# A change to a kernel

A Trainium2 kernel in Tile for eight cores. Each change is traced through the code before it is run; then its result is given, and at the end why.

## The inputs

From the reference program:

~~~python
kernel_name = 'mk_macaron_d2_jaxref_r4_cdb059'
~~~

The reference program's inputs, by name, type and shape, before any split over the cores:

~~~text
L0_attn_emb: bfloat16 [8, 512, 256]
L0_attn_W1: bfloat16 [256, 256]
L0_attn_W2: bfloat16 [256, 256]
L0_attn_W3: bfloat16 [256, 256]
L0_attn_Wo: bfloat16 [256, 256]
L0_ffn_gate_w: bfloat16 [2, 256]
L0_ffn_w1: bfloat16 [2, 256, 1024]
L0_ffn_b1: bfloat16 [2, 1024]
L0_ffn_w2: bfloat16 [2, 1024, 256]
L0_ffn_b2: bfloat16 [2, 256]
L0_ffn_sw1: bfloat16 [256, 1024]
L0_ffn_sb1: bfloat16 [1024]
L0_ffn_sw2: bfloat16 [1024, 256]
L0_ffn_sb2: bfloat16 [256]
L1_attn_Wq: bfloat16 [256, 1024]
L1_attn_Wk: bfloat16 [256, 256]
L1_attn_Wv: bfloat16 [256, 256]
L1_attn_Wo: bfloat16 [1024, 256]
L1_ffn_w_gate: bfloat16 [704, 256]
L1_ffn_w_up: bfloat16 [704, 256]
L1_ffn_w_down: bfloat16 [256, 704]
~~~

## The kernel

This version passes the check below.

~~~python
import math
import numpy as np
import ml_dtypes
import concourse.bass as bass
import concourse.tile as tile
from concourse import mybir
BF = mybir.dt.bfloat16
F32 = mybir.dt.float32
U16 = mybir.dt.uint16
U32 = mybir.dt.uint32
I32 = mybir.dt.int32
ALU = mybir.AluOpType
ACTF = mybir.ActivationFunctionType
AX = mybir.AxisListType
ALL = ("core_a", "core_b", "hbm")
def input_shard_spec():
    return {
        "L0_attn_emb": (ALL, None, None),
        "L1_ffn_w_down": (ALL, None),
    }
def _consts():
    ident = np.eye(128, dtype=np.float32)
    r0 = np.zeros((128, 128), np.float32)
    for i in range(0, 128, 2):
        r0[i + 1, i] = -1.0
        r0[i, i + 1] = 1.0
    r1 = np.zeros((128, 128), np.float32)
    for h in range(0, 128, 64):
        for i in range(32):
            r1[h + i + 32, h + i] = -1.0
            r1[h + i, h + i + 32] = 1.0
    mats = np.concatenate([ident, r0, r1], axis=1).astype(ml_dtypes.bfloat16)
    inv0 = (1.0 / 10000.0 ** (np.arange(0, 32, 2, dtype=np.float32) / np.float32(32))).astype(np.float32)
    t0 = (np.arange(64)[None, :] * 8 + np.arange(8)[:, None]).astype(np.float32)
    f0 = np.repeat(inv0, 2)[:, None, None] * t0[None]
    f0 = np.tile(f0.reshape(32, 512), (4, 1)).astype(np.float32)
    inv1 = (1.0 / 10000.0 ** (np.arange(0, 64, 2, dtype=np.float32) / np.float32(64))).astype(np.float32)
    f1 = np.concatenate([inv1, inv1])[:, None] * np.arange(512, dtype=np.float32)[None]
    f1 = np.tile(f1, (2, 1)).astype(np.float32)
    tabs = np.concatenate([np.cos(f0), np.sin(f0), np.cos(f1), np.sin(f1)], axis=1).astype(ml_dtypes.bfloat16)
    return mats, tabs
class K:
    pass
def kernel(tc: tile.TileContext, ins: dict, outs: list) -> None:
    nc = tc.nc
    from contextlib import ExitStack
    with ExitStack() as ctx:
        _build(ctx, tc, nc, ins, outs)
def _build(ctx, tc, nc, ins, outs):
    P = 128
    out = outs[0]
    cst = ctx.enter_context(tc.tile_pool(name="cst", bufs=1))
    wk = ctx.enter_context(tc.tile_pool(name="wk", bufs=2))
    sm = ctx.enter_context(tc.tile_pool(name="sm", bufs=4))
    ps = ctx.enter_context(tc.psum_pool(name="ps", bufs=1))
    def big():
        return ps.tile([P, 2, 512], F32, name="big", tag="big", bufs=2)
    def acc(tag="acc"):
        return ps.tile([P, 512], F32, name=tag, tag=tag, bufs=2)
    def trp(cols, tag="acc"):
        return ps.tile([P, cols], BF, name=tag + "t", tag=tag, bufs=2)
    mats_np, tabs_np = _consts()
    mats_d = nc.inline_tensor(mats_np, name="c_mats")
    tabs_d = nc.inline_tensor(tabs_np, name="c_tabs")
    pid = nc.sync.partition_id()
    blk = tc.block(schedule_with_timeline_sim=True)
    blk.__enter__()
    xb16 = cst.tile([P, 4, 256], BF, name="xb16")
    xv = ins["L0_attn_emb"][0, :, :].rearrange("(t p) e -> p t e", p=P)
    nc.sync.dma_start(xb16[:, 0:2, :], xv[:, 0:2, :])
    gw = cst.tile([P, 2, 256], BF, name="gw")
    nc.scalar.dma_start(gw[:], ins["L0_ffn_gate_w"][:, :].partition_broadcast(P))
    mats = cst.tile([P, 384], BF, name="mats")
    nc.scalar.dma_start(mats[:], mats_d[:, :])
    ident = mats[:, 0:128]
    nc.sync.dma_start(xb16[:, 2:4, :], xv[:, 2:4, :])
    bias_r = cst.tile([24, 128], BF, name="bias_r")
    nc.scalar.dma_start(bias_r[0:16, :], ins["L0_ffn_b1"][:, :].rearrange("e (j p) -> (e j) p", p=P))
    nc.scalar.dma_start(bias_r[16:24, :], ins["L0_ffn_sb1"][:].rearrange("(j p) -> j p", p=P))
    b2r = cst.tile([3, 256], BF, name="b2r")
    nc.scalar.dma_start(b2r[0:2, :], ins["L0_ffn_b2"][:, :])
    nc.scalar.dma_start(b2r[2:3, :], ins["L0_ffn_sb2"][:].rearrange("(o n) -> o n", o=1))
    w1 = []
    w2 = []
    for e in range(3):
        a = cst.tile([P, 2, 1024], BF, name=f"w1_{e}")
        b = cst.tile([P, 8, 256], BF, name=f"w2_{e}")
        src1 = ins["L0_ffn_sw1"][:, :] if e == 2 else ins["L0_ffn_w1"][e, :, :]
        src2 = ins["L0_ffn_sw2"][:, :] if e == 2 else ins["L0_ffn_w2"][e, :, :]
        w1.append((a, src1))
        w2.append((b, src2))
    for e in (2, 0, 1):
        nc.sync.dma_start(w1[e][0][:], w1[e][1].rearrange("(k p) n -> p k n", p=P))
        nc.sync.dma_start(w2[e][0][:], w2[e][1].rearrange("(j p) n -> p j n", p=P))
    w1 = [a for a, _ in w1]
    w2 = [a for a, _ in w2]
    gu_raw = cst.tile([88, 2, 256], BF, name="gu_raw")
    for i, nm in enumerate(("L1_ffn_w_gate", "L1_ffn_w_up")):
        v = ins[nm][:, :].rearrange("(b j) k -> j b k", j=16)
        for jj in range(2):
            nc.sync.dma_start(
                gu_raw[jj * 44 : (jj + 1) * 44, i, :], v[bass.ds(pid * 2 + jj, 1), :, :].rearrange("o b k -> (o b) k")
            )
    dn_raw = cst.tile([32, 704], BF, name="dn_raw")
    nc.sync.dma_start(dn_raw[:], ins["L1_ffn_w_down"][:, :])
    tabs = cst.tile([P, 4, 512], BF, name="tabs")
    nc.sync.dma_start(tabs[:], tabs_d[:, :].rearrange("p (a f) -> p a f", a=4))
    wa_raw = cst.tile([P, 4, 2, 256], BF, name="wa_raw")
    for i, nm in enumerate(("L0_attn_W1", "L0_attn_W2", "L0_attn_W3", "L0_attn_Wo")):
        nc.sync.dma_start(wa_raw[:, i, :, :], ins[nm][:, :].rearrange("(m p) e -> p m e", p=P))
    wq_raw = cst.tile([P, 2, 1024], BF, name="wq_raw")
    nc.sync.dma_start(wq_raw[:], ins["L1_attn_Wq"][:, :].rearrange("(k p) n -> p k n", p=P))
    wkv = cst.tile([P, 2, 2, 256], BF, name="wkv")
    nc.sync.dma_start(wkv[:, :, 0, :], ins["L1_attn_Wk"][:, :].rearrange("(k p) n -> p k n", p=P))
    nc.sync.dma_start(wkv[:, :, 1, :], ins["L1_attn_Wv"][:, :].rearrange("(k p) n -> p k n", p=P))
    wo1 = cst.tile([P, 8, 256], BF, name="wo1")
    nc.sync.dma_start(wo1[:], ins["L1_attn_Wo"][:, :].rearrange("(c p) n -> p c n", p=P))
    X = [cst.tile([P, 256], F32, name=f"X{t}") for t in range(4)]
    mhalf = cst.tile([P, 2], F32, name="mhalf")
    nc.gpsimd.memset(mhalf[:], -0.5)
    ones = cst.tile([P, 128], BF, name="ones")
    nc.vector.memset(ones[:], 1.0)
    gd = cst.tile([P, 256], F32, name="gd")
    nc.vector.tensor_sub(gd[:], gw[:, 1, :], gw[:, 0, :])
    bt = trp(32)
    nc.tensor.transpose(bt[:, 0:24], bias_r[:], ident[0:24, 0:24])
    bias = cst.tile([P, 24], F32, name="bias")
    nc.vector.tensor_copy(bias[:], bt[:, 0:24])
    wq = cst.tile([P, 2, 1024], BF, name="wq")
    wo_pm = cst.tile([P, 2, 256], BF, name="wo_pm")
    def ln_stats(src):
        st = sm.tile([P, 6], F32, name="st")
        nc.vector.bn_stats(st[:], src)
        mv = sm.tile([P, 2], F32, name="mv")
        nc.vector.bn_aggr(mv[:], st[:])
        ve = sm.tile([P, 1], F32, name="ve")
        nc.gpsimd.tensor_scalar(ve[:], mv[:, 1:2], 1e-5, None, ALU.add)
        rs = sm.tile([P, 1], F32, name="rs")
        nc.gpsimd.tensor_tensor(rs[:], ve[:], mhalf[:, 0:1], ALU.pow)
        return mv, rs
    def normed(src, dst, mv, rs, act=False):
        if act:
            nb = sm.tile([P, 1], F32, name="nb")
            nc.vector.scalar_tensor_tensor(nb[:], mv[:, 0:1], -1.0, rs[:], ALU.mult, ALU.mult)
            nc.scalar.activation(dst, src, ACTF.Identity, bias=nb[:], scale=rs[:])
            return
        nc.vector.tensor_scalar(dst, src, mv[:, 0:1], rs[:], ALU.subtract, ALU.mult)
    flip = [0]
    def evac(dst, src):
        flip[0] ^= 1
        if flip[0]:
            nc.vector.tensor_copy(dst, src)
        else:
            nc.scalar.copy(dst, src)
    den = cst.tile([P, 96], F32, name="den")
    flags = cst.tile([P, 8, 2], BF, name="flags")
    def guard_send():
        lo = sm.tile([P, 96], F32, name="lo", bufs=1)
        nc.vector.tensor_scalar(lo[:], den[:], 1e-30, None, ALU.is_gt)
        ok = sm.tile([P, 96], BF, name="okb", bufs=1)
        nc.vector.scalar_tensor_tensor(ok[:], den[:], 1e30, lo[:], ALU.is_lt, ALU.mult)
        okm = sm.tile([P, 1], F32, name="okm", bufs=1)
        nc.vector.tensor_reduce(okm[:], ok[:], axis=AX.X, op=ALU.min)
        bad = sm.tile([P, 2], BF, name="bad", bufs=1)
        nc.vector.tensor_scalar(bad[:], okm[:].to_broadcast([P, 2]), -1.0, 1.0, ALU.mult, ALU.add)
        a = acc()
        nc.tensor.matmul(a[:, 0:2], lhsT=ones[:], rhs=bad[:], start=True, stop=True)
        fl = sm.tile([P, 2], BF, name="fl", bufs=1)
        nc.vector.tensor_copy(fl[:], a[:, 0:2])
        with tc.collective(replica_groups=[list(range(8))], shared_outs=[flags[:]], sems=1) as cc:
            (recv,) = cc.sems
            inc = cc.remote_dma_broadcast_einops(flags[:], fl[:], remote_sem=recv, repeat="R p f -> S p R f")
            cc.wait_inc(recv, inc, acquire=[flags[:]])
    def guard_value():
        m = sm.tile([1, 1], I32, name="anybad", bufs=1)
        nc.vector.tensor_reduce(m[:], flags[0:1, :, :], axis=AX.XY, op=ALU.max)
        return nc.values_load(m[0:1, 0:1], min_val=0, max_val=128)
    def true_max_exp(dst, lhsT, rhs, scale):
        sp = big()
        nc.tensor.matmul(sp[:, 0, :], lhsT=lhsT, rhs=rhs, start=True, stop=True)
        mx = sm.tile([P, 1], F32, name="mx")
        nc.vector.tensor_reduce(mx[:], sp[:, 0, :], axis=AX.X, op=ALU.max)
        nm = sm.tile([P, 1], F32, name="nm")
        nc.vector.tensor_scalar(nm[:], mx[:], -scale, None, ALU.mult)
        e = wk.tile([P, 512], BF, name="esafe", tag="A")
        nc.scalar.activation(e[:], sp[:, 0, :], ACTF.Exp, bias=nm[:], scale=scale)
        tp = trp(512)
        for kt in range(4):
            nc.tensor.transpose(tp[:, kt * 128 : (kt + 1) * 128], e[:, kt * 128 : (kt + 1) * 128], ident)
        nc.scalar.copy(dst, tp[:].rearrange("p (k q) -> p k q", k=4))
    def ffn0_prep(tiles, hold, first):
        nt = len(tiles)
        xT = wk.tile([P, 3, 2, nt * 128], BF, name=f"xT{nt}")
        hold.append(xT)
        src = [xb16[:, t, :] if first else X[t][:] for t in tiles]
        lns = [ln_stats(s) for s in src]
        yield 1.5
        for q in range(nt):
            mv, rs = lns[q]
            xn = wk.tile([P, 3, 256], BF, name="xn3")
            junk = wk.tile([P, 256], F32, name="junk", bufs=1)
            g = sm.tile([P, 1], F32, name="g")
            nc.vector.scalar_tensor_tensor(
                junk[:], src[q], mv[:, 0:1], gd[:], ALU.subtract, ALU.mult, accum_out=g[:]
            )
            m1 = sm.tile([P, 1], F32, name="m1")
            nc.vector.tensor_scalar(m1[:], g[:], 0.0, None, ALU.is_gt)
            normed(src[q], xn[:, 2, :], mv, rs)
            nc.vector.tensor_scalar(xn[:, 1, :], xn[:, 2, :], m1[:], None, ALU.mult)
            nc.vector.tensor_sub(xn[:, 0, :], xn[:, 2, :], xn[:, 1, :])
            yield 1.0
            tp = trp(768, "fa" if first else "acc")
            for e in (2, 1, 0):
                for k in range(2):
                    nc.tensor.transpose(
                        tp[:, (e * 2 + k) * 128 : (e * 2 + k + 1) * 128], xn[:, e, k * 128 : (k + 1) * 128], ident
                    )
            tv = tp[:].rearrange("p (e k t) -> p e k t", e=3, k=2)
            nc.scalar.copy(xT[:, 2, :, q * 128 : (q + 1) * 128], tv[:, 2, :, :])
            nc.vector.tensor_copy(xT[:, 0:2, :, q * 128 : (q + 1) * 128], tv[:, 0:2, :, :])
            yield 0.5
    def ffn0_main(tiles, hold, first, dve):
        xT = hold[0]
        nt = len(tiles)
        ac = acc("fa" if first else "acc")
        nc.tensor.matmul(
            ac[:, 0 : nt * 256],
            lhsT=ones[0:3, :],
            rhs=b2r[:, :].unsqueeze(1).to_broadcast([3, nt, 256]),
            start=True,
            stop=False,
        )
        todo = []
        def second(item):
            n, e, j, hT = item
            for q in range(nt):
                nc.tensor.matmul(
                    ac[:, q * 256 : (q + 1) * 256],
                    lhsT=hT[:, q * 128 : (q + 1) * 128],
                    rhs=w2[e][:, j, :],
                    start=False,
                    stop=(n == 23 and q == nt - 1),
                )
        n = 0
        for e in (2, 0, 1):
            for jp in range(4):
                hp = big()
                for ji in range(2):
                    j = jp * 2 + ji
                    for k in range(2):
                        nc.tensor.matmul(
                            hp[:, ji, 0 : nt * 128],
                            lhsT=w1[e][:, k, j * 128 : (j + 1) * 128],
                            rhs=xT[:, e, k, :],
                            start=(k == 0),
                            stop=(k == 1),
                        )
                    hT = wk.tile([P, nt * 128], BF, name=f"hT{nt}", bufs=6)
                    bc = bias[:, e * 8 + j : e * 8 + j + 1]
                    if n % dve != dve - 1:
                        nc.scalar.activation(hT[:], hp[:, ji, 0 : nt * 128], ACTF.Relu, bias=bc)
                    else:
                        nc.vector.tensor_scalar(hT[:], hp[:, ji, 0 : nt * 128], bc, 0.0, ALU.add, ALU.max)
                    todo.append((n, e, j, hT))
                    n += 1
                    if len(todo) > (3 if nt == 2 else 4):
                        second(todo.pop(0))
                    yield 0.27 * nt
        while todo:
            second(todo.pop(0))
        yield 0.5
        for q in range(nt):
            t = tiles[q]
            src = xb16[:, t, :] if first else X[t][:]
            nc.vector.scalar_tensor_tensor(X[t][:], ac[:, q * 256 : (q + 1) * 256], 0.5, src, ALU.mult, ALU.add)
        yield 0.5
    waT = cst.tile([P, 3, 2, 256], BF, name="waT")
    woT = cst.tile([P, 2, 256], BF, name="woT")
    def attn0_weights():
        for m in range(2):
            nc.gpsimd.tensor_copy(
                wo_pm[:, m, :].rearrange("p (q s) -> p q s", q=8),
                wa_raw[:, 3, m, :].rearrange("p (s q) -> p q s", q=8),
            )
        for k in range(2):
            for cp in range(2):
                nc.gpsimd.tensor_copy(
                    wq[:, k, cp * 512 : (cp + 1) * 512].rearrange("p (g e d) -> p g e d", g=4, e=2),
                    wq_raw[:, k, cp * 512 : (cp + 1) * 512].rearrange("p (e g d) -> p g e d", e=2, g=4),
                )
        for i in range(3):
            tp = trp(512, "acc")
            for m in range(2):
                for k in range(2):
                    nc.tensor.transpose(
                        tp[:, k * 256 + m * 128 : k * 256 + (m + 1) * 128],
                        wa_raw[:, i, m, k * 128 : (k + 1) * 128],
                        ident,
                    )
            evac(waT[:, i, :, :], tp[:].rearrange("p (k n) -> p k n", k=2))
            yield 2.0
        tp = trp(512, "acc")
        for m in range(2):
            for kc in range(2):
                nc.tensor.transpose(
                    tp[:, kc * 256 + m * 128 : kc * 256 + (m + 1) * 128],
                    wo_pm[:, m, kc * 128 : (kc + 1) * 128],
                    ident,
                )
        evac(woT[:], tp[:].rearrange("p (k n) -> p k n", k=2))
        yield 0.5
    o0 = cst.tile([P, 4, 256], BF, name="o0")
    def attn0(t, safe=False):
        xT = wk.tile([P, 2, 128], BF, name="xTa")
        mv, rs = ln_stats(X[t][:])
        yield 1.5
        xn = wk.tile([P, 256], BF, name="xn1")
        normed(X[t][:], xn[:], mv, rs)
        tp = trp(256)
        for k in range(2):
            nc.tensor.transpose(tp[:, k * 128 : (k + 1) * 128], xn[:, k * 128 : (k + 1) * 128], ident)
        nc.vector.tensor_copy(xT[:], tp[:].rearrange("p (k t) -> p k t", k=2))
        yield 0.8
        qk = acc()
        for pb in range(8):
            for k in range(2):
                for w in range(2):
                    for g in range(2):
                        r = 32 * (2 * w + g)
                        nc.tensor.matmul(
                            qk[r : r + 32, pb * 64 : (pb + 1) * 64],
                            lhsT=waT[:, w, k, pb * 32 : (pb + 1) * 32],
                            rhs=xT[:, k, g * 64 : (g + 1) * 64],
                            start=(k == 0),
                            stop=(k == 1),
                            tile_position=(0, r),
                        )
        qkb = wk.tile([P, 512], BF, name="qkb", tag="qkb", bufs=2)
        nc.scalar.copy(qkb[:], qk[:])
        A = wk.tile([P, 512], BF, name="A0", tag="A")
        B = wk.tile([P, 512], BF, name="B0", tag="B")
        nc.vector.tensor_mul(A[:], qkb[:], tabs[:, 0, :])
        nc.vector.tensor_mul(B[:], qkb[:], tabs[:, 1, :])
        yield 1.5
        vp = acc()
        for g in range(2):
            for o in range(2):
                for k in range(2):
                    nc.tensor.matmul(
                        vp[64 * o : 64 * o + 64, g * 128 : (g + 1) * 128],
                        lhsT=xT[:, k, g * 64 : (g + 1) * 64],
                        rhs=waT[:, 2, k, :].rearrange("p (kt o d) -> p o kt d", o=2, d=32)[:, o, :, :],
                        start=(k == 0),
                        stop=(k == 1),
                    )
        v0 = wk.tile([P, 2, 4, 33], BF, name="v0")
        nc.gpsimd.memset(v0[:], 1.0)
        nc.vector.tensor_copy(v0[:, :, :, 0:32], vp[:, 0:256].rearrange("p (g kt d) -> p g kt d", g=2, kt=4))
        yield 0.5
        rp = big()
        for w in range(2):
            m = slice(64 * w, 64 * w + 64)
            nc.tensor.matmul(rp[0:64, w, :], lhsT=ident[:, m], rhs=A[:], start=True, stop=False)
            nc.tensor.matmul(
                rp[0:64, w, :], lhsT=mats[:, 128 + 64 * w : 192 + 64 * w], rhs=B[:], start=False, stop=True
            )
        qkT = wk.tile([64, 2, 512], BF, name="qkT0", bufs=2)
        nc.scalar.copy(
            qkT[:, 0, :].rearrange("p (u b s) -> p b u s", u=2, b=8),
            rp[0:64, 0, :].rearrange("p (b u s) -> p b u s", b=8, u=2),
        )
        nc.vector.tensor_copy(qkT[:, 1, :], rp[0:64, 1, :])
        yield 1.5
        ex = wk.tile([P, 4, 2, 512], BF, name="ex", tag="ex")
        for g in range(2 if safe else 0):
            for c in range(4):
                true_max_exp(
                    ex[:, :, g, c * 128 : (c + 1) * 128],
                    qkT[32 * g : 32 * g + 32, 0, c * 128 : (c + 1) * 128],
                    qkT[32 * g : 32 * g + 32, 1, :],
                    1.0 / math.sqrt(8.0),
                )
        for kt in range(0 if safe else 4):
            sp = big()
            for g in range(2):
                nc.tensor.matmul(
                    sp[:, g, :],
                    lhsT=qkT[32 * g : 32 * g + 32, 1, kt * 128 : (kt + 1) * 128],
                    rhs=qkT[32 * g : 32 * g + 32, 0, :],
                    start=True,
                    stop=True,
                )
            nc.scalar.activation(ex[:, kt, :, :], sp[:], ACTF.Exp, scale=1.0 / math.sqrt(8.0))
            yield 0.9
        yield 0.5
        ac = acc()
        for g in range(2):
            for c in range(4):
                for kt in range(4):
                    nc.tensor.matmul(
                        ac[:, (c * 2 + g) * 33 : (c * 2 + g + 1) * 33],
                        lhsT=ex[:, kt, g, c * 128 : (c + 1) * 128],
                        rhs=v0[:, g, kt, :],
                        start=(kt == 0),
                        stop=(kt == 3),
                    )
        a = ac[:, 0:264].rearrange("p (c g d) -> p c g d", c=4, g=2)
        rd = den[:, t * 8 : t * 8 + 8].rearrange("p (c g d) -> p c g d", c=4, d=1)
        nc.vector.reciprocal(rd, a[:, :, :, 32:33])
        nc.vector.tensor_mul(
            o0[:, :, t * 64 : t * 64 + 64].rearrange("p c (g d) -> p c g d", g=2),
            a[:, :, :, 0:32],
            rd.to_broadcast([P, 4, 2, 32]),
        )
        yield 1.5
    def attn0_out(u):
        for st in range(2):
            t = u * 2 + st
            f = acc()
            for kc in range(2):
                nc.tensor.matmul(
                    f[:, 0:256],
                    lhsT=woT[:, kc, st * 128 : (st + 1) * 128],
                    rhs=o0[:, u * 2 + kc, :],
                    start=(kc == 0),
                    stop=(kc == 1),
                )
            nc.vector.tensor_add(X[t][:], X[t][:], f[:, 0:256])
        yield 1.0
    def quant_w(dst, src, rows, nb):
        n = nb * 16
        am = sm.tile([P, 44], F32, name="am_w", bufs=2)
        nc.vector.tensor_reduce(am[0:rows, 0:nb], src, axis=AX.X, op=ALU.max, apply_absolute_value=True)
        sc = sm.tile([P, 44], F32, name="sc_w", bufs=2)
        nc.vector.tensor_scalar(sc[0:rows, 0:nb], am[0:rows, 0:nb], 1.0 / 6.0, 1e-12, ALU.mult, ALU.max)
        iv = sm.tile([P, 44], F32, name="iv_w", bufs=2)
        nc.vector.reciprocal(iv[0:rows, 0:nb], sc[0:rows, 0:nb])
        nc.vector.tensor_scalar(iv[0:rows, 0:nb], iv[0:rows, 0:nb], 1.0 - 2.0**-22, None, ALU.mult)
        v = wk.tile([P, 704], F32, name="v_w", bufs=1)
        C = wk.tile([P, 704], F32, name="C_w", bufs=1)
        vv = v[0:rows, 0:n].rearrange("p (b j) -> p b j", j=16)
        cv = C[0:rows, 0:n].rearrange("p (b j) -> p b j", j=16)
        nc.vector.tensor_mul(vv, src, iv[0:rows, 0:nb].unsqueeze(2).to_broadcast([rows, nb, 16]))
        nc.vector.tensor_scalar(
            C[0:rows, 0:n].bitcast(U32), v[0:rows, 0:n].bitcast(U32), 0x7F800000, 0x00400000, ALU.bitwise_and, ALU.bitwise_or
        )
        nc.vector.tensor_scalar(C[0:rows, 0:n], C[0:rows, 0:n], 2.0**22, 1.5 * 2.0**22, ALU.mult, ALU.max)
        nc.vector.tensor_add(v[0:rows, 0:n], v[0:rows, 0:n], C[0:rows, 0:n])
        nc.vector.tensor_sub(v[0:rows, 0:n], v[0:rows, 0:n], C[0:rows, 0:n])
        nc.vector.tensor_mul(dst, vv, sc[0:rows, 0:nb].unsqueeze(2).to_broadcast([rows, nb, 16]))
        yield 3.0
    def quant_a(dst, src, nb):
        n = nb * 16
        am = sm.tile([P, 44], F32, name="am")
        nc.vector.tensor_reduce(
            am[:, 0:nb], src.rearrange("p j b -> p b j"), axis=AX.X, op=ALU.max, apply_absolute_value=True
        )
        w = n / 1600
        yield 2 * w
        sc = sm.tile([P, 44], F32, name="sc")
        nc.vector.tensor_scalar(sc[:, 0:nb], am[:, 0:nb], 1.0 / 6.0, 1e-12, ALU.mult, ALU.max)
        i16 = sm.tile([P, 44], BF, name="i16")
        with nc.allow_low_precision("bf16 reciprocal of the block scale"):
            nc.vector.reciprocal(i16[:, 0:nb], sc[:, 0:nb])
        s16 = sm.tile([P, 44], BF, name="s16")
        nc.gpsimd.tensor_copy(s16[:, 0:nb], sc[:, 0:nb])
        yield 0.5
        v = wk.tile([P, 704], BF, name="v_a")
        C = wk.tile([P, 704], BF, name="C_a")
        r = wk.tile([P, 704], BF, name="r_a")
        def jb(x):
            return x[:, 0:n].rearrange("p (j b) -> p j b", j=16)
        def bc(x):
            return x[:, 0:nb].unsqueeze(1).to_broadcast([P, 16, nb])
        nc.vector.tensor_mul(jb(v), src, bc(i16))
        yield 0.13 + w
        nc.vector.tensor_scalar(C[:, 0:n].bitcast(U16), v[:, 0:n].bitcast(U16), 0x7F80, 0x0040, ALU.bitwise_and, ALU.bitwise_or)
        yield 0.13 + w / 2
        nc.vector.tensor_scalar(C[:, 0:n], C[:, 0:n], 64.0, 96.0, ALU.mult, ALU.max)
        yield 0.13 + w / 2
        nc.vector.tensor_add(r[:, 0:n], v[:, 0:n], C[:, 0:n])
        yield 0.13 + w
        nc.vector.tensor_sub(r[:, 0:n], r[:, 0:n], C[:, 0:n])
        yield 0.13 + w
        nc.vector.tensor_mul(dst, jb(r), bc(s16))
        yield 0.2 + w
    NG = 544
    mine = cst.tile([P, NG], BF, name="mine")
    G = cst.tile([P, 8, NG], BF, name="G")
    def fp4_weights():
        nc.gpsimd.memset(mine[:], 0.0)
        guq = cst.tile([88, 2, 256], BF, name="guq")
        for i in range(2):
            yield from quant_w(
                guq[:, i, :].rearrange("p (j b) -> p b j", j=16),
                gu_raw[:, i, :].rearrange("p (b j) -> p b j", j=16),
                88,
                16,
            )
        dnq = cst.tile([32, 704], BF, name="dnq")
        yield from quant_w(
            dnq[:, :].rearrange("p (j b) -> p b j", j=16),
            dn_raw[:, :].rearrange("p (b j) -> p b j", j=16),
            32,
            44,
        )
        tp = trp(544, "fa")
        for i in range(2):
            for k in range(2):
                o = i * 176 + k * 88
                nc.tensor.transpose(tp[:, o : o + 88], guq[:, i, k * 128 : (k + 1) * 128], ident[0:88, 0:88])
        for c in range(6):
            o = 352 + c * 32
            f = min(c * 128, 576)
            nc.tensor.transpose(tp[:, o : o + 32], dnq[:, f : f + 128], ident[0:32, 0:32])
        nc.vector.tensor_copy(mine[:, 0:512], tp[:, 0:512])
        nc.vector.tensor_copy(mine[64:128, 512:544], tp[64:128, 512:544])
        with tc.collective(replica_groups=[list(range(8))], shared_outs=[G[:]], sems=1) as cc:
            (recv,) = cc.sems
            inc = cc.remote_dma_broadcast_einops(G[:], mine[:], remote_sem=recv, repeat="R p f -> S p R f")
            cc.wait_inc(recv, inc, acquire=[G[:]])
        yield 1.0
    def ffn1(t, dst, act=True):
        mv, rs = ln_stats(X[t][:])
        yield 1.5
        xn = wk.tile([P, 256], BF, name="xn4", tag="xn1")
        normed(
            X[t][:].rearrange("p (b j) -> p b j", j=16), xn[:].rearrange("p (j b) -> p b j", j=16), mv, rs, act
        )
        yield 0.4
        xq = wk.tile([P, 256], BF, name="xq")
        yield from quant_a(xq[:].rearrange("p (j b) -> p j b", j=16), xn[:].rearrange("p (j b) -> p j b", j=16), 16)
        tp = trp(256, "fa")
        for k in range(2):
            nc.tensor.transpose(tp[:, k * 128 : (k + 1) * 128], xq[:, k * 128 : (k + 1) * 128], ident)
        xqT = wk.tile([P, 2, 128], BF, name="xqT")
        nc.scalar.copy(xqT[:], tp[:].rearrange("p (k t) -> p k t", k=2))
        yield 0.9
        h = wk.tile([P, 2, 352], BF, name="h1")
        def gate_up(hv, i):
            a = acc("fa")
            for k in range(2):
                nc.tensor.matmul(
                    a[:, 0:352],
                    lhsT=xqT[:, k, :],
                    rhs=G[:, hv * 4 : hv * 4 + 4, i * 176 + k * 88 : i * 176 + (k + 1) * 88],
                    start=(k == 0),
                    stop=(k == 1),
                )
            return a
        for hv in range(2):
            ga = gate_up(hv, 0)
            ua = gate_up(hv, 1)
            yield 0.5
            th = wk.tile([P, 352], BF, name="th")
            nc.scalar.activation(th[:], ga[:, 0:352], ACTF.Tanh, scale=0.5)
            if act:
                ub = wk.tile([P, 352], BF, name="ub")
                nc.scalar.copy(ub[:], ua[:, 0:352])
            yield 0.6
            s = wk.tile([P, 352], BF, name="sg")
            nc.vector.scalar_tensor_tensor(s[:], th[:], 1.0, ga[:, 0:352], ALU.add, ALU.mult)
            yield 0.5
            nc.vector.tensor_mul(h[:, hv, :], s[:], ub[:] if act else ua[:, 0:352])
            yield 0.2
        yield 0.4
        hq = wk.tile([P, 704], BF, name="hq")
        yield from quant_a(hq[:].rearrange("p (j b) -> p j b", j=16), h[:].rearrange("p a (j b) -> p (a j) b", j=8), 44)
        tp = trp(768, "fa")
        for c in range(6):
            f = min(c * 128, 576)
            nc.tensor.transpose(tp[:, c * 128 : (c + 1) * 128], hq[:, f : f + 128], ident)
        hT = wk.tile([P, 6, 128], BF, name="hqT")
        nc.scalar.copy(hT[:], tp[:].rearrange("p (c t) -> p c t", c=6))
        yield 1.2
        a = acc("fa")
        for c in range(6):
            nc.tensor.matmul(
                a[:, 0:256],
                lhsT=hT[:, c, :],
                rhs=G[:, :, 352 + c * 32 : 352 + (c + 1) * 32],
                start=(c == 0),
                stop=(c == 5),
            )
        yield 0.9
        nc.vector.scalar_tensor_tensor(dst, a[:, 0:256], 0.25, X[t][:], ALU.mult, ALU.add)
        yield 0.5
    xT1 = cst.tile([P, 2, 512], BF, name="xT1")
    qT = cst.tile([P, 8, 512], BF, name="qT")
    kT = cst.tile([P, 2, 512], BF, name="kT")
    v1 = cst.tile([P, 4, 4, 65], BF, name="v1")
    def attn1_pre(hf):
        if hf == 0:
            nc.gpsimd.memset(v1[:], 1.0)
        ts = slice(hf * 256, hf * 256 + 256)
        lns = [ln_stats(X[2 * hf + q][:]) for q in range(2)]
        yield 1.5
        for q in range(2):
            t = 2 * hf + q
            mv, rs = lns[q]
            xn = wk.tile([P, 256], BF, name="xn1")
            normed(X[t][:], xn[:], mv, rs, True)
            tp = trp(256)
            for k in range(2):
                nc.tensor.transpose(tp[:, k * 128 : (k + 1) * 128], xn[:, k * 128 : (k + 1) * 128], ident)
            nc.scalar.copy(xT1[:, :, t * 128 : (t + 1) * 128], tp[:].rearrange("p (k t) -> p k t", k=2))
            yield 0.8
        todo = []
        def second(item):
            m0, nm, A, B = item
            for h in range(0, nm, 2):
                rp = acc()
                nc.tensor.matmul(rp[:], lhsT=ident, rhs=A[:, h : h + 2, :], start=True, stop=False)
                nc.tensor.matmul(rp[:], lhsT=mats[:, 256:384], rhs=B[:, h : h + 2, :], start=False, stop=True)
                dst = kT[:, :, ts] if m0 < 0 else qT[:, m0 + h : m0 + h + 2, ts]
                nc.scalar.copy(dst, rp[:].rearrange("p (m t) -> p m t", m=2))
        for m0, nm in ((-2, 2), (0, 4), (4, 4)):
            qp = big()
            qv = qp[:].rearrange("p a (m t) -> p (a m) t", m=2)
            for m in range(nm):
                for k in range(2):
                    lt = wkv[:, k, 0, m * 128 : (m + 1) * 128] if m0 < 0 else wq[:, k, (m0 + m) * 128 : (m0 + m + 1) * 128]
                    nc.tensor.matmul(qv[:, m, :], lhsT=lt, rhs=xT1[:, k, ts], start=(k == 0), stop=(k == 1))
            qb = wk.tile([P, 4, 256], BF, name="qb", tag="qb", bufs=1)
            nc.scalar.copy(qb[:, 0:nm, :], qv[:, 0:nm, :])
            A = wk.tile([P, 4, 256], BF, name="A1", tag="A")
            B = wk.tile([P, 4, 256], BF, name="B1", tag="B")
            nc.vector.tensor_mul(A[:, 0:nm, :], qb[:, 0:nm, :], tabs[:, 2, ts].unsqueeze(1).to_broadcast([P, nm, 256]))
            nc.vector.tensor_mul(B[:, 0:nm, :], qb[:, 0:nm, :], tabs[:, 3, ts].unsqueeze(1).to_broadcast([P, nm, 256]))
            todo.append((m0, nm, A, B))
            if m0 < 0:
                for q in range(2):
                    t = 2 * hf + q
                    vp = acc()
                    for k in range(2):
                        nc.tensor.matmul(
                            vp[:, 0:256],
                            lhsT=xT1[:, k, t * 128 : (t + 1) * 128],
                            rhs=wkv[:, k, 1, :],
                            start=(k == 0),
                            stop=(k == 1),
                        )
                    nc.scalar.copy(v1[:, t, :, 0:64], vp[:, 0:256].rearrange("p (c d) -> p c d", c=4))
            yield 1.0
            if len(todo) > 1:
                second(todo.pop(0))
            yield 1.0
        while todo:
            second(todo.pop(0))
        yield 1.0
    def attn1(qts, ready, safe=False):
        o = {}
        def av(unit, e):
            qt, cp, ex = unit
            if cp == 0 and e == 0:
                o[qt] = wk.tile([P, 1024], BF, name="o1")
            c = 2 * cp + e
            ac = acc()
            for g in range(4):
                for kt in range(4):
                    nc.tensor.matmul(
                        ac[:, g * 65 : (g + 1) * 65],
                        lhsT=ex[:, kt, e, g * 128 : (g + 1) * 128],
                        rhs=v1[:, kt, c, :],
                        start=(kt == 0),
                        stop=(kt == 3),
                    )
            a = ac[:, 0:260].rearrange("p (g d) -> p g d", g=4)
            s0 = 32 + qt * 16 + c * 4
            rd = den[:, s0 : s0 + 4].unsqueeze(2)
            nc.vector.reciprocal(rd, a[:, :, 64:65])
            nc.vector.tensor_mul(
                o[qt][:, c * 256 : (c + 1) * 256].rearrange("p (g d) -> p g d", g=4),
                a[:, :, 0:64],
                rd.to_broadcast([P, 4, 64]),
            )
        def finish(qt):
            tp = trp(1024)
            for c in range(8):
                nc.tensor.transpose(tp[:, c * 128 : (c + 1) * 128], o[qt][:, c * 128 : (c + 1) * 128], ident)
            oT = wk.tile([P, 8, 128], BF, name="oT", bufs=1)
            nc.vector.tensor_copy(oT[:], tp[:].rearrange("p (c t) -> p c t", c=8))
            yield 0.9
            f = acc()
            for c in range(8):
                nc.tensor.matmul(f[:, 0:256], lhsT=oT[:, c, :], rhs=wo1[:, c, :], start=(c == 0), stop=(c == 7))
            nc.vector.tensor_add(X[qt][:], X[qt][:], f[:, 0:256])
            ready.add(("attn1", qt))
        prev = None
        for qt in qts:
            for cp in range(2):
                ex = wk.tile([P, 4, 2, 512], BF, name="ex1", tag="ex")
                if safe:
                    for e in range(2):
                        for g in range(4):
                            true_max_exp(
                                ex[:, :, e, g * 128 : (g + 1) * 128],
                                qT[64 * e : 64 * e + 64, cp * 4 + g, qt * 128 : (qt + 1) * 128],
                                kT[64 * e : 64 * e + 64, cp, :],
                                0.125,
                            )
                for kt in range(4):
                    while not safe and kt == 2 and "k1" not in ready:
                        yield 0.2
                    if not safe:
                        sp = big()
                        for e in range(2):
                            nc.tensor.matmul(
                                sp[:, e, :],
                                lhsT=kT[64 * e : 64 * e + 64, cp, kt * 128 : (kt + 1) * 128],
                                rhs=qT[64 * e : 64 * e + 64, cp * 4 : cp * 4 + 4, qt * 128 : (qt + 1) * 128],
                                start=True,
                                stop=True,
                            )
                        nc.scalar.activation(ex[:, kt, :, :], sp[:], ACTF.Exp, scale=0.125)
                        yield 0.9
                    if prev is not None and kt in (1, 2):
                        av(prev, kt - 1)
                        yield 0.3
                if prev is not None and prev[1] == 1:
                    yield from finish(prev[0])
                prev = (qt, cp, ex)
        av(prev, 0)
        av(prev, 1)
        yield 0.8
        yield from finish(prev[0])
        yield 0.5
    done = set()
    def run(*gens):
        live = [[0.0, i, g] for i, g in enumerate(gens)]
        while live:
            it = min(live, key=lambda x: (x[0], x[1]))
            try:
                it[0] += next(it[2])
            except StopIteration:
                live.remove(it)
    def task(name, gen, *after):
        while not all(a in done for a in after):
            yield 0.2
        yield from gen
        done.add(name)
    def send(t):
        every = cst.tile([P, 8, 256], BF, name="every", tag="every", bufs=2)
        with tc.collective(replica_groups=[list(range(8))], shared_outs=[every[:]], sems=1) as cc:
            (recv,) = cc.sems
            inc = cc.remote_dma_broadcast_einops(every[:], Y[t][:], remote_sem=recv, repeat="R p f -> S p R f")
            cc.wait_inc(recv, inc, acquire=[every[:]])
        nc.sync.dma_start(out[:, t * 128 : (t + 1) * 128, :].rearrange("r p f -> p r f"), every[:])
        yield 0.5
    Y = [cst.tile([P, 256], BF, name=f"Y{t}") for t in range(4)]
    def lazy(f, *a):
        yield from f(*a)
    def once(f):
        f()
        yield 0.5
    def network():
        ca = [[0, 1], [2], [3]]
        cb = [[0], [1], [2], [3]]
        ha = [[] for _ in ca]
        hb = [[] for _ in cb]
        tasks = []
        for i, c in enumerate(ca):
            tasks.append(task(f"p{i}", ffn0_prep(c, ha[i], True), *([f"p{i - 1}"] if i else [])))
        for i, c in enumerate(ca):
            tasks.append(
                task(f"f{i}", lazy(ffn0_main, c, ha[i], True, 2 if i else 4), f"p{i}", *([f"f{i - 1}"] if i else []))
            )
        tasks.append(task("wa", attn0_weights(), "p2"))
        tasks.append(task("wf", fp4_weights(), "wa"))
        for t in range(4):
            tasks.append(task(f"a{t}", attn0(t), f"f{max(t - 1, 0)}", "wa"))
        tasks.append(task("u0", attn0_out(0), "a0", "a1", "a2", "a3"))
        tasks.append(task("u1", attn0_out(1), "u0"))
        for i, c in enumerate(cb):
            tasks.append(task(f"q{i}", ffn0_prep(c, hb[i], False), "u0" if c[0] < 2 else "u1"))
        for i, c in enumerate(cb):
            tasks.append(
                task(f"g{i}", lazy(ffn0_main, c, hb[i], False, 4), f"q{i}", *([f"g{i - 1}"] if i else []))
            )
        for t in range(4):
            tasks.append(task(f"h{t}", ffn1(t, X[t][:]), f"g{t}"))
        tasks.append(task("k0", attn1_pre(0), "h0", "h1"))
        tasks.append(task("k1", attn1_pre(1), "h2", "h3"))
        tasks.append(task("at", attn1(range(4), done), "k0"))
        for t in range(4):
            tasks.append(task(f"y{t}", ffn1(t, Y[t][:], t > 0), ("attn1", t)))
            if t == 3:
                tasks.append(task("gs", once(guard_send), "s2"))
            tasks.append(task(f"s{t}", send(t), f"y{t}", *(["gs"] if t == 3 else [])))
        run(*tasks)
    network()
    blk.__exit__(None, None, None)
    anybad = guard_value()
    with tc.If(anybad != 0):
        hold = [[], [], [], []]
        chain = []
        halves = ([0, 1], [2, 3])
        for i, c in enumerate(halves):
            chain += [ffn0_prep(c, hold[i], True), lazy(ffn0_main, c, hold[i], True, 2)]
        chain += [attn0(t, True) for t in range(4)] + [attn0_out(0), attn0_out(1)]
        for i, c in enumerate(halves):
            chain += [ffn0_prep(c, hold[2 + i], False), lazy(ffn0_main, c, hold[2 + i], False, 2)]
        chain += [ffn1(t, X[t][:]) for t in range(4)]
        chain += [attn1_pre(0), attn1_pre(1)]
        for t in range(4):
            chain += [attn1([t], set(), True), ffn1(t, Y[t][:]), send(t)]
        for g in chain:
            run(g)
~~~

## The check

Each version is built for the chip and then run in the instruction-level simulator with its race detector on. The run must end, and the outputs must be finite and agree with the reference within bounds. A version can fail by a data race, a semaphore race, a deadlock, NaN or inf, wrong values, a read of memory that it has not written, or a refusal by the build. The simulator fills memory that was never written with NaN and refuses most reads of bytes that still belong to an earlier tile. Tile gives a tile its slot at its first write; tiles of one tag take their slots in the order in which the code first writes them, while other ready work may be reordered; a deadlock over slots is found when the kernel is built.

## Change 1, to the kernel above

~~~diff
--- before.py
+++ after.py
@@ -52,17 +52,27 @@
     cst = ctx.enter_context(tc.tile_pool(name="cst", bufs=1))
     wk = ctx.enter_context(tc.tile_pool(name="wk", bufs=2))
     sm = ctx.enter_context(tc.tile_pool(name="sm", bufs=4))
-    ps = ctx.enter_context(tc.psum_pool(name="ps", bufs=1))
+    psum = {}
+    def psum_phase(name):
+        if "cm" in psum:
+            psum["cm"].__exit__(None, None, None)
+        psum["cm"] = tc.psum_pool(name=name, bufs=1, reuse_waits="tile")
+        psum["pool"] = psum["cm"].__enter__()
+        psum["first"] = name == "psA"
     def big():
-        return ps.tile([P, 2, 512], F32, name="big", tag="big", bufs=2)
+        return psum["pool"].tile([P, 2, 512], F32, name="big", tag="big", bufs=2)
+    def bank(tag, cols=512, dtype=F32):
+        bufs = {"sb": 3, "hp": 2, "ac": 1, "acc": 2, "fa": 2}[tag]
+        return psum["pool"].tile([P, cols], dtype, name=tag, tag=tag, bufs=bufs)
     def acc(tag="acc"):
-        return ps.tile([P, 512], F32, name=tag, tag=tag, bufs=2)
+        return bank(tag)
     def trp(cols, tag="acc"):
-        return ps.tile([P, cols], BF, name=tag + "t", tag=tag, bufs=2)
+        return bank(tag, cols, BF)
     mats_np, tabs_np = _consts()
     mats_d = nc.inline_tensor(mats_np, name="c_mats")
     tabs_d = nc.inline_tensor(tabs_np, name="c_tabs")
     pid = nc.sync.partition_id()
+    psum_phase("psA")
     blk = tc.block(schedule_with_timeline_sim=True)
     blk.__enter__()
     xb16 = cst.tile([P, 4, 256], BF, name="xb16")
@@ -176,14 +186,14 @@
         nc.vector.tensor_reduce(m[:], flags[0:1, :, :], axis=AX.XY, op=ALU.max)
         return nc.values_load(m[0:1, 0:1], min_val=0, max_val=128)
     def true_max_exp(dst, lhsT, rhs, scale):
-        sp = big()
-        nc.tensor.matmul(sp[:, 0, :], lhsT=lhsT, rhs=rhs, start=True, stop=True)
+        sp = acc("sb") if psum["first"] else acc("fa")
+        nc.tensor.matmul(sp[:], lhsT=lhsT, rhs=rhs, start=True, stop=True)
         mx = sm.tile([P, 1], F32, name="mx")
-        nc.vector.tensor_reduce(mx[:], sp[:, 0, :], axis=AX.X, op=ALU.max)
+        nc.vector.tensor_reduce(mx[:], sp[:], axis=AX.X, op=ALU.max)
         nm = sm.tile([P, 1], F32, name="nm")
         nc.vector.tensor_scalar(nm[:], mx[:], -scale, None, ALU.mult)
         e = wk.tile([P, 512], BF, name="esafe", tag="A")
-        nc.scalar.activation(e[:], sp[:, 0, :], ACTF.Exp, bias=nm[:], scale=scale)
+        nc.scalar.activation(e[:], sp[:], ACTF.Exp, bias=nm[:], scale=scale)
         tp = trp(512)
         for kt in range(4):
             nc.tensor.transpose(tp[:, kt * 128 : (kt + 1) * 128], e[:, kt * 128 : (kt + 1) * 128], ident)
@@ -209,7 +219,7 @@
             nc.vector.tensor_scalar(xn[:, 1, :], xn[:, 2, :], m1[:], None, ALU.mult)
             nc.vector.tensor_sub(xn[:, 0, :], xn[:, 2, :], xn[:, 1, :])
             yield 1.0
-            tp = trp(768, "fa" if first else "acc")
+            tp = trp(768, "acc")
             for e in (2, 1, 0):
                 for k in range(2):
                     nc.tensor.transpose(
@@ -222,7 +232,7 @@
     def ffn0_main(tiles, hold, first, dve):
         xT = hold[0]
         nt = len(tiles)
-        ac = acc("fa" if first else "acc")
+        ac = acc("ac" if psum["first"] else "acc")
         nc.tensor.matmul(
             ac[:, 0 : nt * 256],
             lhsT=ones[0:3, :],
@@ -241,31 +251,30 @@
                     start=False,
                     stop=(n == 23 and q == nt - 1),
                 )
-        n = 0
-        for e in (2, 0, 1):
-            for jp in range(4):
-                hp = big()
-                for ji in range(2):
-                    j = jp * 2 + ji
-                    for k in range(2):
-                        nc.tensor.matmul(
-                            hp[:, ji, 0 : nt * 128],
-                            lhsT=w1[e][:, k, j * 128 : (j + 1) * 128],
-                            rhs=xT[:, e, k, :],
-                            start=(k == 0),
-                            stop=(k == 1),
-                        )
-                    hT = wk.tile([P, nt * 128], BF, name=f"hT{nt}", bufs=6)
-                    bc = bias[:, e * 8 + j : e * 8 + j + 1]
-                    if n % dve != dve - 1:
-                        nc.scalar.activation(hT[:], hp[:, ji, 0 : nt * 128], ACTF.Relu, bias=bc)
-                    else:
-                        nc.vector.tensor_scalar(hT[:], hp[:, ji, 0 : nt * 128], bc, 0.0, ALU.add, ALU.max)
-                    todo.append((n, e, j, hT))
-                    n += 1
-                    if len(todo) > (3 if nt == 2 else 4):
-                        second(todo.pop(0))
-                    yield 0.27 * nt
+        w = nt * 128
+        for n in range(24):
+            e, j = (2, 0, 1)[n // 8], n % 8
+            if n % (4 // nt) == 0:
+                hp = bank("hp")[:] if psum["first"] else big()[:, 0, :]
+            o = n % (4 // nt) * w
+            for k in range(2):
+                nc.tensor.matmul(
+                    hp[:, o : o + w],
+                    lhsT=w1[e][:, k, j * 128 : (j + 1) * 128],
+                    rhs=xT[:, e, k, :],
+                    start=(k == 0),
+                    stop=(k == 1),
+                )
+            hT = wk.tile([P, w], BF, name=f"hT{nt}", bufs=6)
+            bc = bias[:, e * 8 + j : e * 8 + j + 1]
+            if n % dve != dve - 1:
+                nc.scalar.activation(hT[:], hp[:, o : o + w], ACTF.Relu, bias=bc)
+            else:
+                nc.vector.tensor_scalar(hT[:], hp[:, o : o + w], bc, 0.0, ALU.add, ALU.max)
+            todo.append((n, e, j, hT))
+            if len(todo) > (3 if nt == 2 else 5):
+                second(todo.pop(0))
+            yield 0.27 * nt
         while todo:
             second(todo.pop(0))
         yield 0.5
@@ -357,19 +366,19 @@
         nc.gpsimd.memset(v0[:], 1.0)
         nc.vector.tensor_copy(v0[:, :, :, 0:32], vp[:, 0:256].rearrange("p (g kt d) -> p g kt d", g=2, kt=4))
         yield 0.5
-        rp = big()
+        rp = [acc("sb"), acc("sb")]
         for w in range(2):
             m = slice(64 * w, 64 * w + 64)
-            nc.tensor.matmul(rp[0:64, w, :], lhsT=ident[:, m], rhs=A[:], start=True, stop=False)
+            nc.tensor.matmul(rp[w][0:64, :], lhsT=ident[:, m], rhs=A[:], start=True, stop=False)
             nc.tensor.matmul(
-                rp[0:64, w, :], lhsT=mats[:, 128 + 64 * w : 192 + 64 * w], rhs=B[:], start=False, stop=True
+                rp[w][0:64, :], lhsT=mats[:, 128 + 64 * w : 192 + 64 * w], rhs=B[:], start=False, stop=True
             )
         qkT = wk.tile([64, 2, 512], BF, name="qkT0", bufs=2)
         nc.scalar.copy(
             qkT[:, 0, :].rearrange("p (u b s) -> p b u s", u=2, b=8),
-            rp[0:64, 0, :].rearrange("p (b u s) -> p b u s", b=8, u=2),
+            rp[0][0:64, :].rearrange("p (b u s) -> p b u s", b=8, u=2),
         )
-        nc.vector.tensor_copy(qkT[:, 1, :], rp[0:64, 1, :])
+        nc.vector.tensor_copy(qkT[:, 1, :], rp[1][0:64, :])
         yield 1.5
         ex = wk.tile([P, 4, 2, 512], BF, name="ex", tag="ex")
         for g in range(2 if safe else 0):
@@ -381,17 +390,17 @@
                     1.0 / math.sqrt(8.0),
                 )
         for kt in range(0 if safe else 4):
-            sp = big()
             for g in range(2):
+                sp = acc("sb")
                 nc.tensor.matmul(
-                    sp[:, g, :],
+                    sp[:],
                     lhsT=qkT[32 * g : 32 * g + 32, 1, kt * 128 : (kt + 1) * 128],
                     rhs=qkT[32 * g : 32 * g + 32, 0, :],
                     start=True,
                     stop=True,
                 )
-            nc.scalar.activation(ex[:, kt, :, :], sp[:], ACTF.Exp, scale=1.0 / math.sqrt(8.0))
-            yield 0.9
+                nc.scalar.activation(ex[:, kt, g, :], sp[:], ACTF.Exp, scale=1.0 / math.sqrt(8.0))
+                yield 0.5
         yield 0.5
         ac = acc()
         for g in range(2):
@@ -504,7 +513,7 @@
             32,
             44,
         )
-        tp = trp(544, "fa")
+        tp = trp(544, "acc")
         for i in range(2):
             for k in range(2):
                 o = i * 176 + k * 88
@@ -734,6 +743,9 @@
                 it[0] += next(it[2])
             except StopIteration:
                 live.remove(it)
+    def chain(*gens):
+        for g in gens:
+            yield from g
     def task(name, gen, *after):
         while not all(a in done for a in after):
             yield 0.2
@@ -766,11 +778,14 @@
                 task(f"f{i}", lazy(ffn0_main, c, ha[i], True, 2 if i else 4), f"p{i}", *([f"f{i - 1}"] if i else []))
             )
         tasks.append(task("wa", attn0_weights(), "p2"))
-        tasks.append(task("wf", fp4_weights(), "wa"))
+        tasks.append(task("wf", fp4_weights(), "f1"))
         for t in range(4):
             tasks.append(task(f"a{t}", attn0(t), f"f{max(t - 1, 0)}", "wa"))
         tasks.append(task("u0", attn0_out(0), "a0", "a1", "a2", "a3"))
         tasks.append(task("u1", attn0_out(1), "u0"))
+        run(*tasks)
+        tasks = []
+        psum_phase("psB")
         for i, c in enumerate(cb):
             tasks.append(task(f"q{i}", ffn0_prep(c, hb[i], False), "u0" if c[0] < 2 else "u1"))
         for i, c in enumerate(cb):
@@ -789,20 +804,21 @@
             tasks.append(task(f"s{t}", send(t), f"y{t}", *(["gs"] if t == 3 else [])))
         run(*tasks)
     network()
+    psum["cm"].__exit__(None, None, None)
+    del psum["cm"]
     blk.__exit__(None, None, None)
     anybad = guard_value()
     with tc.If(anybad != 0):
         hold = [[], [], [], []]
-        chain = []
         halves = ([0, 1], [2, 3])
+        psum_phase("psA")
         for i, c in enumerate(halves):
-            chain += [ffn0_prep(c, hold[i], True), lazy(ffn0_main, c, hold[i], True, 2)]
-        chain += [attn0(t, True) for t in range(4)] + [attn0_out(0), attn0_out(1)]
+            run(chain(ffn0_prep(c, hold[i], True), lazy(ffn0_main, c, hold[i], True, 2)))
+        run(chain(*[attn0(t, True) for t in range(4)], attn0_out(0), attn0_out(1)))
+        psum_phase("psB")
         for i, c in enumerate(halves):
-            chain += [ffn0_prep(c, hold[2 + i], False), lazy(ffn0_main, c, hold[2 + i], False, 2)]
-        chain += [ffn1(t, X[t][:]) for t in range(4)]
-        chain += [attn1_pre(0), attn1_pre(1)]
+            run(chain(ffn0_prep(c, hold[2 + i], False), lazy(ffn0_main, c, hold[2 + i], False, 2)))
+        run(chain(*[ffn1(t, X[t][:]) for t in range(4)], attn1_pre(0), attn1_pre(1)))
         for t in range(4):
-            chain += [attn1([t], set(), True), ffn1(t, Y[t][:]), send(t)]
-        for g in chain:
-            run(g)
+            run(chain(attn1([t], set(), True), ffn1(t, Y[t][:]), send(t)))
+        psum["cm"].__exit__(None, None, None)
~~~

### Trace

1. The hunks, in the diff's order.
   - Pools: `ps` becomes two successive PSUM pools, `psA` and `psB`, opened by `psum_phase`; tags `sb` 3, `hp` 2, `ac` 1, `acc` 2, `fa` 2, `big` 2 pairs.
   - `true_max_exp`: tile from `sb` or `fa`.
   - `ffn0_prep`: `tp` always from `acc`.
   - `ffn0_main`: `ac` from `ac` in psA, else `acc`; `hp` packs 4//nt blocks in one bank; the nt=1 todo limit goes from 4 to 5.
   - `attn0`: `rp` becomes two `sb` banks; each score bank gets its own exp.
   - `fp4_weights`: `tp` from `acc`.
   - New generator `chain`; `wf` waits for `f1`.
   - `network`: `run(*tasks)` after `u1`, then `psum_phase("psB")`, then the rest in a second run.
   - The tail and the `If` branch open and close the pools.

2. Banks. psA uses `sb` 3 + `hp` 2 + `ac` 1 + `acc` 2 = 8. Does phase A still call `big` or `fa`? `bt`, the `attn0` tiles, `attn0_weights`, `fp4_weights` and `attn0_out` use `acc` or `sb`; `ffn0_main` takes `bank("hp")`. No. psB uses `big` 2x2 + `acc` 2 + `fa` 2 = 8, and its `true_max_exp` takes `fa`. Both total 8, the bank count the Trainium skill gives. The widest bf16 tile, `trp(1024)`, is 2048 bytes: one bank.

3. `psum_phase` closes the old pool after `run` has emitted every psA instruction. How `reuse_waits="tile"` orders psB's first writes after psA's last reads is in the builder and is not printed. `psum["first"]` is read when a generator runs: psA generators run before the switch, and the others after it. No stale value.

4. `hp` packing. nt=1: n=0 takes a tile at o=0, n=3 has o=384, n=4 takes a new tile, n=23 has o=384. nt=2: o is 0 or 256. Does `start=(k == 0)` of a later block damage an earlier one in the bank? The Trainium skill's PSUM page says `first_mm` clears bits over the bank and not data; the earlier block's k=1 matmul has already been issued and TensorE completes in order, so nothing is still being accumulated there. The long group in `ac` has its own bank. A PE write beside an ACT read of the same bank is serialized by the bank-level dependency tracking. Closed.

5. `hT` has 6 buffers. With nt=1, five wait in `todo`, the sixth is written and appended, length 6 > 5, and `second` is issued for the first. The seventh write follows the first's reads. Exactly 6 live; closed, since the f and g tasks each follow one another.

6. `attn0`. `rp[0]` and `rp[1]` take two of three `sb` slots and are read in the same step; each `sp` is written and read in one step. `ex[:, kt, g, :]` covers all 4x2 blocks. Can an `sb` tile wait for an `ex` slot (2) held by an earlier tile? By virtual time f0 ends near 18.5 (24 x 0.54 + 1.0 after p0 at 4.5), so a0 and a1 start there, first write `ex` near 24.3 and issue their value matmuls near 28.8. a2 starts after f1, near 26, and writes `ex` near 31.8; a3 near 39. The value matmuls come first. Closed.

7. `wf` after `f1`: it reads `gu_raw`, `dn_raw` and `ident`, none made by `wa`. Its `acc` tile is written and read in one step. It ends inside the first run, so `G` is written before phase B reads it. Closed.

8. Second run: tasks q0..q3, g0..g3, and on. Their conditions are `"u0" if c[0] < 2 else "u1"`. Both names are in `done` before the second run, because the first run ended with them. So all four q tasks start at virtual time 0. Before the change, q2 and q3 waited a further `yield 1.0` for u1. What does this do to the order of `acc` first writes?
   - Time 0: q0, q1, q2, q3 run `ln_stats`, then `yield 1.5`.
   - Time 1.5: each writes `xn`, then `yield 1.0`.
   - Time 2.5: each runs `tp = trp(768, "acc")`, the transposes and the two copies into `xT`, then `yield 0.5`. g0 polls every 0.2, and q0 is not in `done` yet.
   - Time 3.0: q0 enters `done`; g0's next poll lets `ac = acc(... "acc")` be written.
   
   The first-write order of tag `acc` is therefore tp(q0), tp(q1), tp(q2), tp(q3), ac(g0).

9. Can those five go through two slots? `xT = wk.tile([P, 3, 2, nt * 128], BF, name=f"xT{nt}")` comes from `wk` with `bufs=2`. The phase A tiles p1 and p2 are released once f1 and f2 end. Then:
   - tp(q0) and tp(q1) copy into the two `xT` slots and free both `acc` banks.
   - tp(q2) takes one bank. Its copies `nc.scalar.copy(xT[:, 2, ...])` and `nc.vector.tensor_copy(xT[:, 0:2, ...])` need a third `xT` slot. That slot frees only when g0's last `rhs=xT[:, e, k, :]` matmul has read q0's tile.
   - tp(q3) takes the other bank; its `xT` needs a second released slot.
   - ac(g0) is fifth and has no bank.

10. Can g0 finish reading q0's `xT` without `ac`? Its first-layer matmuls use `big`, so some run. Each block writes an `hT`, and only six exist. `second`, which accumulates into `ac`, is the only reader that releases `hT`. After six `hT` tiles the relu or vector op stalls, then the two `big` tiles stay held, then the matmuls stop, far short of n=23. q0's `xT` is never released. Likewise g1 cannot help: its task follows g0 and its `ac` comes later in the same tag.
   
    The cycle: ac(g0) needs a bank from tp(q2) or tp(q3); tp(q2) needs an `xT` slot; the `xT` slot needs g0's whole loop; the loop needs ac(g0). Reordering other ready work cannot help, since first writes of one tag keep code order.

11. Did the earlier version have this order? With u0 done at T, q0 starts by T+0.2 and g0 writes `ac` by about T+3.4. u1 starts at T or later and yields 1.0, so q2's `tp` comes no earlier than T+3.5. `ac` was first there and kept its bank, while q2 and q3 used the other in turn. The count is consistent with that version passing; the new `run` boundary removes the stagger.

12. `If` branch: `chain` runs sequentially with nt=2, each prep followed by its main, so `acc` is not filled this way. Closed.

13. Weighing: the packing, `sb` and `wf` changes close. The cycle of steps 8 to 10 follows from the order in which the code writes, on every schedule, and would be met when the build allots slots, before any simulation. The forecast is a deadlock over the `acc` and `xT1` slots at the start of phase B.

Verdict before the run: it deadlocks (chance of passing: 5 in 100).

### Result

The version deadlocked.

~~~text
concourse.bass_interp.DeadlockException: Deadlock detected!
Tile xT1_1513 (needed by I-1592, InstTensorCopy from kernel.py::229) is waiting for a slot of tag 'xT1' (without tag= or offset=, a tile's tag is its name) of pool 'wk' (bufs=2); all of that tag's slots are held by xT1_1495, xT1_1504.
Tile acc_1603 (needed by I-1604, InstMatmult from kernel.py::236) is waiting for a slot of tag 'acc' (without tag= or offset=, a tile's tag is its name) of pool 'psB' (bufs=2); all of that tag's slots are held by acc_1585, acc_1594.
Tile big_1663 (needed by I-1664, InstMatmult from kernel.py::261) is waiting for a slot of tag 'big' (without tag= or offset=, a tile's tag is its name) of pool 'psB' (bufs=2); all of that tag's slots are held by big_1622, big_1642.
Tile hT1_1634 (needed by I-1635, InstActivation from kernel.py::271) is waiting for a slot of tag 'hT1' (without tag= or offset=, a tile's tag is its name) of pool 'wk' (bufs=6); all of that tag's slots are held by hT1_1608, hT1_1612, hT1_1616, hT1_1620, hT1_1625, hT1_1629.
If the tiles on a line above must be live at the same time, raise bufs= for their tag or give some of them another tag.
Core 0, ins I-1593, InstTensorCopy from kernel.py::230 deadlocked waiting for instruction I-1592, InstTensorCopy from kernel.py::229 to complete in instruction I-1593
Core 0, ins I-1601, InstTensorCopy from kernel.py::229 deadlocked waiting for instruction I-1592, InstTensorCopy from kernel.py::229 to start in instruction I-1601
Core 0, ins I-1602, InstTensorCopy from kernel.py::230 deadlocked waiting for instruction I-1601, InstTensorCopy from kernel.py::229 to complete in instruction I-1602
Core 0, ins I-1631, InstMatmult from kernel.py::247 deadlocked waiting for instruction I-1604, InstMatmult from kernel.py::236 to start in instruction I-1631
Core 0, ins I-1636, InstMatmult from kernel.py::247 deadlocked waiting for instruction I-1631, InstMatmult from kernel.py::247 to start in instruction I-1636
[cut]
~~~

## Trying a fix

Steps 8 to 10 found it: `xT1_1513` is q2's `xT`, `acc_1603` is g0's `ac`, blocked by `acc_1585` and `acc_1594`, the `tp` tiles of q2 and q3; `hT1_1634` and `big_1663` are g0's stalled loop. The repair must hold q2 and q3 until an `xT` slot frees.

~~~diff
--- before.py
+++ after.py
@@ -788,5 +788,5 @@
         psum_phase("psB")
         for i, c in enumerate(cb):
-            tasks.append(task(f"q{i}", ffn0_prep(c, hb[i], False), "u0" if c[0] < 2 else "u1"))
+            tasks.append(task(f"q{i}", ffn0_prep(c, hb[i], False), *([f"g{i - 2}"] if i > 1 else [])))
         for i, c in enumerate(cb):
             tasks.append(
~~~

q2 now follows g0 and q3 follows g1, so each new `xT` finds a slot whose readers are already in the code. Tag `acc` then carries at most one long `ac` and one short tile. The u0 and u1 conditions were already met; Tile tracks the data in `X`. The virtual times of g0 to g3 barely move. The risk is a fault the deadlock hid, chiefly in the handover from psA to psB or the `fa` slots. A pass is likelier than not. Chance of passing: 77 in 100.

The patched version passed the check.

The run confirms that holding q2 and q3 back ends the deadlock, and the `fa` slots and the psA to psB handover showed no second fault in the simulator; the patched version was not run on a chip. The patch cures the fault: no `tp` of q2 or q3 is written before the loop that frees its `xT` slot. It gives up writing the layer norms of q2 and q3 ahead of g0. The pools, the packing and the separate exps stay. The statement above that the repair must hold q2 and q3 until an `xT` slot frees is too strict: it is enough that `ac` of g0 comes before the `tp` tiles of q2 and q3 in tag `acc`, as in the passing kernel.

## Why change 1 failed

The deciding rule comes from the check's text: tiles of one tag are first written in code order, so a later tile of a tag cannot take a bank ahead of an earlier one, whatever other work is reordered.

In the passing kernel u0, u1 and the q tasks shared one run, and u1's `yield 1.0` placed q2's `tp` after g0's `ac`. The new `run` boundary removed that brake.

On a chip. The build stops while the instructions are being ordered, so no program exists and nothing reaches a chip.

The trace in hindsight. Steps 8 to 10 decided it, and they hold: the message shows two `xT1`, two `acc`, two `big` and six `hT1` slots held. Step 6's time recounts: 24 x 0.54 + 1.0 = 13.96, and 4.5 + 13.96 = 18.46. Step 3 left the unprinted `reuse_waits` behaviour open; the patched version's pass supports it only for the order that ran in the simulator. Step 11's margin of about 0.1 is an estimate from polling, consistent with the earlier pass.

To carry over. When a task list is split into two runs, recheck each condition that names a task of the first run: it now holds at once, so recount first-write order against the `bufs` of every shared tag.
